# A change to a kernel

A Trainium2 kernel in raw Bass. Each change is traced through the code before it is run; then its result is given, and at the end why.

## The inputs

The reference program's inputs, by name, type and shape:

~~~text
x: float32 [8, 256, 256]
ctx_1024: float32 [8, 77, 256]
L0_attn_Wq: float32 [256, 16, 64]
L0_attn_Wkv_down: float32 [256, 64]
L0_attn_Wk_up: float32 [64, 16, 64]
L0_attn_Wv_up: float32 [64, 16, 64]
L0_attn_Wout: float32 [16, 64, 256]
L0_xattn_q_w: float32 [256, 256]
L0_xattn_q_b: float32 [256]
L0_xattn_kv_w: float32 [512, 256]
L0_xattn_kv_b: float32 [512]
L0_xattn_qn_w: float32 [16]
L0_xattn_qn_b: float32 [16]
L0_xattn_kn_w: float32 [16]
L0_xattn_kn_b: float32 [16]
L0_xattn_out_w: float32 [256, 256]
L0_xattn_out_b: float32 [256]
L0_ffn_gate_w: float32 [8, 256]
L0_ffn_w_gate: float32 [8, 1024, 256]
L0_ffn_w_up: float32 [8, 1024, 256]
L0_ffn_w_down: float32 [8, 256, 1024]
L1_attn_wq: float32 [256, 1024]
L1_attn_wk: float32 [256, 1024]
L1_attn_wv: float32 [256, 1024]
L1_attn_wo: float32 [1024, 256]
L1_attn_rel_emb: float32 [32, 16]
L1_xattn_Wq: float32 [256, 256]
L1_xattn_Wkv: float32 [512, 256]
L1_xattn_Wout: float32 [256, 256]
L1_xattn_bout: float32 [256]
L1_ffn_norm1_w: float32 [256]
L1_ffn_norm2_w: float32 [256]
L1_ffn_wq: float32 [256, 256]
L1_ffn_wk: float32 [256, 256]
L1_ffn_wv: float32 [256, 256]
L1_ffn_wo: float32 [256, 256]
L1_ffn_router_w: float32 [256, 8]
L1_ffn_sh_gate: float32 [256, 512]
L1_ffn_sh_up: float32 [256, 512]
L1_ffn_sh_down: float32 [512, 256]
L1_ffn_e_gate: float32 [8, 256, 512]
L1_ffn_e_up: float32 [8, 256, 512]
L1_ffn_e_down: float32 [8, 512, 256]
~~~

## The kernel

This version passes the check below. Parts that the changes do not touch are left out, as marked.

~~~python
from contextlib import ExitStack
import concourse.bass as bass
from concourse import mybir
F32 = mybir.dt.float32
F32R = mybir.dt.float32r
BF16 = mybir.dt.bfloat16
I32 = mybir.dt.int32
U32 = mybir.dt.uint32
ALU = mybir.AluOpType
ACT = mybir.ActivationFunctionType
AX_X = mybir.AxisListType.X
P = 128
B = 8
S = 256
D = 256
H = 16
TT = S // P
KD = D // P
NT = B * TT
# ... lines 20 to 22 left out
LN_EPS = 1e-5
# ... lines 24 to 26 left out
EULER = 2.718281828459045
def bcast(ap, axis, n):
    ap = ap.unsqueeze(axis)
    shape = list(ap.shape)
    shape[axis] = n
    return ap.broadcast_to(shape)
# ... lines 33 to 41 left out
class Chain:
    def __init__(self, eng, sem, before):
        self.eng, self.sem, self.before, self.n = eng, sem, before, 0
    def done(self, ins):
        ins.then_inc(self.sem, 1)
        self.n += 1
    def wait(self):
        self.eng.wait_ge(self.sem, self.before + self.n)
    def __call__(self, ins):
        self.done(ins)
        self.wait()
def make_constants(nc, ctx):
    ident = ctx.enter_context(nc.sbuf_tensor("ident", [P, P], F32))
# ... lines 55 to 58 left out
    sums = nc.dram_tensor("moe_sums", [B * S + P, D], F32).ap()
    zeroed = ctx.enter_context(nc.semaphore("const_zeroed"))
    made = ctx.enter_context(nc.semaphore("const_made"))
# ... lines 62 to 80 left out
    ident = consts[0]
# ... lines 82 to 94 left out
        def sb(n, shape, dt=F32):
            return ctx.enter_context(nc.sbuf_tensor(f"{name}_{n}", shape, dt))
        sem = Semaphores(nc, name)
        ctx.callback(sem.close)
        xb = sb("xb", [P, RX, TT, D])
        xT = sb("xT", [P, 2, KD, S], F32R)
        cb = sb("cb", [P, CT, D])
        cT = sb("cT", [P, 2, KD, KB + 2], F32R)
        raw = sb("raw", [P, KD, 3 * D])
# ... lines 104 to 109 left out
        top = sb("top", [P, 2, TT, P])
        pT = sb("pT", [P, 2, 4, S])
        ones = sb("ones", [P, 2, 2, HD])
# ... lines 113 to 119 left out
        stats = sb("stats", [P, TT, 6])
        mv = sb("mv", [P, TT, 2])
        rstd = sb("rstd", [P, TT])
# ... lines 123 to 155 left out
        w_centred, w_high, w_ready = sem("w_centred"), sem("w_high"), sem("w_ready")
        w_zeroed = sem("w_zeroed")
        zeroed, rows_set, halves, c_zeroed = sem("zeroed"), sem("rows_set"), sem("halves"), sem("c_zeroed")
# ... lines 159 to 164 left out
        ln_step, rs_asked, rs_done = sem("ln_step"), sem("rs_asked"), sem("rs_done")
# ... lines 166 to 172 left out
        block = ctx.enter_context(nc.Block())
# ... lines 174 to 217 left out
        def bank(what, b):
            return psF[:, NUMBER[what, b] % NF, :]
# ... lines 220 to 759 left out
                dve.tensor_tensor(q, bank(("top",), n)[:, 0:S], q, ALU.add).then_inc(q_shifted, 1)
# ... lines 761 to 885 left out
def narrow_stage(nc, name, kind, consts, x_in, x_out, w, extra_out=None):
    ident = consts[0]
# ... lines 888 to 900 left out
    with ExitStack() as ctx:
        def sb(n, shape, dt=F32):
            return ctx.enter_context(nc.sbuf_tensor(f"{name}_{n}", shape, dt))
        sem = Semaphores(nc, name)
        ctx.callback(sem.close)
        xb = sb("xb", [P, RX, TT, D])
        xT = sb("xT", [P, 2, KD, S], F32R)
        raw = sb("raw", [P, KD, 3 * D])
# ... lines 909 to 913 left out
        top = sb("top", [P, 2, TT, P])
        pT = sb("pT", [P, 2, 4, KT * S])
        ones = sb("ones", [P, 2, 2, HD])
# ... lines 917 to 921 left out
        stats = sb("stats", [P, TT, 6])
        mv = sb("mv", [P, TT, 2])
        rstd = sb("rstd", [P, TT])
# ... lines 925 to 961 left out
            xs = sb("xs", [P, TT, D])
# ... lines 963 to 965 left out
            base = sb("base", [P, TT, D])
        psS = ctx.enter_context(nc.psum_tensor(f"{name}_psS", [P, 2 if ctxed else 4, 512], F32))
# ... lines 968 to 970 left out
        w_in, w_scaled, w_high, w_ready = sem("w_in"), sem("w_scaled"), sem("w_high"), sem("w_ready")
        zeroed, rows_set, halves, c_zeroed = sem("zeroed"), sem("rows_set"), sem("halves"), sem("c_zeroed")
# ... lines 973 to 980 left out
        ln_step, rs_asked, rs_done = sem("ln_step"), sem("rs_asked"), sem("rs_done")
# ... lines 982 to 990 left out
        block = ctx.enter_context(nc.Block())
# ... lines 992 to 1023 left out
        def bank(what, b):
            return psF[:, NUMBER[what, b] % NF, :]
# ... lines 1026 to 1584 left out
                dve.tensor_tensor(q, bank(("top",), n)[:, 0:S], q, ALU.add).then_inc(q_shifted, 1)
# ... lines 1586 to 1688 left out
def wide_stage(nc, name, kind, consts, x_in, x_out, w):
    ident, ident_bf, mask_bf = consts[:3]
# ... lines 1691 to 1698 left out
    RX = 4
    RP = 3
    with ExitStack() as ctx:
        def sb(n, shape, dt=F32):
            return ctx.enter_context(nc.sbuf_tensor(f"{name}_{n}", shape, dt))
        sem = Semaphores(nc, name)
        ctx.callback(sem.close)
        xb = sb("xb", [P, RX, TT, D])
        xT = sb("xT", [P, 2, KD, S], F32R)
        probs = sb("probs", [P, RP, 2, PW])
        nmx = sb("nmx", [P, RP, 2, TT])
        sums = sb("sums", [P, RP, 2, TT])
# ... lines 1711 to 1716 left out
        stats = sb("stats", [P, TT, 6])
        mv = sb("mv", [P, TT, 2])
        rstd = sb("rstd", [P, TT])
# ... lines 1720 to 1730 left out
            wd = sb("wd", [P, 2, KD, P], F32R)
# ... lines 1732 to 1746 left out
            bias = sb("bias", [P, H, 3 * P])
# ... lines 1748 to 1757 left out
        psS = ctx.enter_context(nc.psum_tensor(f"{name}_psS", [P, 4, 512], F32))
# ... lines 1759 to 1773 left out
        ln_step, rs_asked, rs_done, halves = sem("ln_step"), sem("rs_asked"), sem("rs_done"), sem("halves")
        x_ready, x_stored = sem("x_ready"), sem("x_stored")
        block = ctx.enter_context(nc.Block())
# ... lines 1777 to 1989 left out
            def turn(g):
                pe.wait_ge(p_norm, g + 1)
                if g:
                    pe.wait_ge(t_taken, g)
                for j in range(2):
                    for k in range(BLOCKS):
                        at = k if latent else 2 * (k % 2) + k // 2
                        for r in range(2):
                            q = slice(64 * r, 64 * r + 64)
                            n = (j * BLOCKS + k) * 64
                            last = pe.transpose(psT[:, r, n:n + 64], probs[q, g % RP, j, at * P:(at + 1) * P], ident[q, q])
                last.then_inc(t_ready, 1)
# ... lines 2002 to 2120 left out
        def _(dve):
            if latent:
# ... lines 2123 to 2127 left out
                for quarter in range(4):
# ... lines 2129 to 2131 left out
                    ins = dve.tensor_tensor(dst[:, 1, :], psS[:, quarter, :], dst[:, 0, :], ALU.subtract)
# ... lines 2133 to 2137 left out
            else:
                for n, k in ((0, "q"), (1, "k")):
                    dve.wait_ge(pre_high, n + 1)
                    dve.tensor_tensor(wqkv[k][:, 1, :, :].rearrange("p a b -> p (a b)"), raw[k],
                                      wqkv[k][:, 0, :, :].rearrange("p a b -> p (a b)"), ALU.subtract).then_inc(lowered[n], 1)
            def set_bias():
                for h in range(H):
                    dve.wait_ge(pre_ready, h + 2)
                    dve.tensor_copy(bias[:, h, :], psT[:, h % 2, 0:3 * P]).then_inc(bias_made, 1)
            def row_max(g):
                r, slot = g % RP, 2 * (g % 2)
# ... lines 2149 to 2164 left out
            def inverse(g):
                r = g % RP
                dve.wait_ge(p_exp, g + 1)
                dve.reciprocal(rinv[:, r, :, :].rearrange("p h t -> p (h t)"),
                               sums[:, r, :, :].rearrange("p h t -> p (h t)")).then_inc(r_ready, 1)
# ... lines 2170 to 2175 left out
            def out_low(g):
                dve.wait_ge(o_high, g + 1)
                dve.tensor_tensor(oT[:, 1, g % NP, :], psO[:, 0:S], oT[:, 0, g % NP, :], ALU.subtract).then_inc(o_taken, 1)
            def take(what, b):
                if what[0] == "xT":
                    dve.wait_ge(item_high, HIGHS[what, b] + 1)
                    dve.tensor_tensor(xT[:, 1, :, :].rearrange("p c s -> p (c s)"), psF[:],
                                      xT[:, 0, :, :].rearrange("p c s -> p (c s)"), ALU.subtract).then_inc(item_taken, 1)
# ... lines 2184 to 2187 left out
            step = Chain(dve, ln_step, 0)
            def spread(b):
                dve.wait_ge(item_taken, taken(("out",), b))
                for t in range(TT):
                    step.done(dve.bn_stats(stats[:, t, :], y[:, t, :]))
                step.wait()
                for t in range(TT):
                    step.done(dve.bn_aggr(mv[:, t, :], stats[:, t, :]))
                step.wait()
                dve.tensor_scalar(rstd[:], mv[:, :, 1], LN_EPS, None, ALU.add).then_inc(rs_asked, 1)
            def finish(b):
# ... lines 2199 to 2201 left out
                for t in range(TT):
                    last = dve.tensor_scalar(xn[:, t, :], y[:, t, :], mv[:, t, 0:1], rstd[:, t:t + 1],
                                             ALU.subtract, ALU.mult)
# ... lines 2205 to 2218 left out
                if g >= 2:
                    out_low(g - 2)
                if (b, p, 0) in SLOTS:
                    take(*ORDER[SLOTS[b, p, 0]])
                copy_turned(g)
                if (b, p, 1) in SLOTS:
                    take(*ORDER[SLOTS[b, p, 1]])
                if b and p == 3:
                    spread(b - 1)
                if b and p == 5:
                    finish(b - 1)
            out_low(G - 2)
            out_low(G - 1)
# ... lines 2232 to 2285 stand in the diff
        sem = Semaphores(nc, "ec")
        ctx.callback(sem.close)
# ... lines 2288 to 2425 stand in the diff
                        for n, (c, a, b) in enumerate(products):
# ... lines 2427 to 2578 stand in the diff
    FC = F // P
    KT = K * NT
    NR = rows.shape[0] // P
    NG = NT + NR
    RX, RY = 4, 3
    GR = 4
    with ExitStack() as ctx:
        def sb(n, shape, dt=F32):
            return ctx.enter_context(nc.sbuf_tensor(f"moe_{n}", shape, dt))
        sem = Semaphores(nc, "moe")
        ctx.callback(sem.close)
        wts = sb("wts", [P, E + 1, 3, KD * F])
        router = sb("router", [P, KD, E])
        hx = sb("hx", [P, NT, ROW])
        xT = sb("xT", [P, NT, KD, P])
        acc = sb("acc", [P, NT, D])
        xg = sb("xg", [P, RX, ROW])
        gT = sb("gT", [P, 2, KD, P])
        h = sb("h", [P, 2, F])
        hT = sb("hT", [P, 2, FC, P])
# ... lines 2599 to 2601 left out
        iota = sb("iota", [P, E])
# ... lines 2603 to 2605 left out
        euler = sb("euler", [P, NT])
        halves = sb("halves", [P, NT])
# ... lines 2608 to 2610 left out
        hot = sb("hot", [P, K, NT, E])
        r1 = sb("r1", [P, NT])
        top = sb("top", [P, K, NT])
        first = sb("first", [P, NT])
        weight = sb("weight", [P, K, NT])
# ... lines 2616 to 2623 left out
        place_at = sb("place_at", [P, KT], U32)
# ... lines 2625 to 2627 left out
        stats = sb("stats", [P, NT, 6])
        mv = sb("mv", [P, NT, 2])
        rstd = sb("rstd", [P, NT])
        shift = sb("shift", [P, NT])
        psG = ctx.enter_context(nc.psum_tensor("moe_psG", [P, 2, 512], F32))
        psU = ctx.enter_context(nc.psum_tensor("moe_psU", [P, 2, 512], F32))
        psH = ctx.enter_context(nc.psum_tensor("moe_psH", [P, 512], F32))
        psX = ctx.enter_context(nc.psum_tensor("moe_psX", [P, 512], F32))
        psY = ctx.enter_context(nc.psum_tensor("moe_psY", [P, 512], F32))
        psR = ctx.enter_context(nc.psum_tensor("moe_psR", [P, 512], F32))
        router_loaded, shared_loaded, experts_loaded = sem("router_loaded"), sem("shared_loaded"), sem("experts_loaded")
        x_loaded = [sem(f"x_loaded{b}") for b in range(B)]
        base_loaded = sem("base_loaded")
        made, masked, ids_ready = sem("made"), sem("masked"), sem("ids_ready")
        tokens_turned, tokens_ready = sem("tokens_turned"), sem("tokens_ready")
        logits_ready, shifted, exps = sem("logits_ready"), sem("shifted"), sem("exps")
        route, hot_ready, ranks_ready = sem("route"), sem("hot_ready"), sem("ranks_ready")
# ... lines 2645 to 2649 left out
        gate_ready, up_ready, silu_ready, h_ready = sem("gate_ready"), sem("up_ready"), sem("silu_ready"), sem("h_ready")
        h_turned, hT_ready = sem("h_turned"), sem("hT_ready")
        y_ready, y_taken, y_added, base_stored = sem("y_ready"), sem("y_taken"), sem("y_added"), sem("base_stored")
        sums_loaded = [sem(f"sums_loaded{n}") for n in range(NT // GR)]
        ln_step, var_ready, rstd_ready, shift_ready = sem("ln_step"), sem("var_ready"), sem("rstd_ready"), sem("shift_ready")
        out_ready, stored = sem("out_ready"), sem("stored")
        def bank(b):
            return (psG, psU)[b % 2][:, b // 2 % 2, :]
        with nc.Block() as block:
            @block.sync
            def _(sp):
                def load(e, gate, up, down, done):
                    for j, src in enumerate((gate, up, down)):
                        n = KD if j < 2 else FC
                        sp.dma_start(wts[:, e, j, :].rearrange("p (c f) -> p c f", c=n), src).then_inc(done, 16)
# ... lines 2665 to 2759 left out
                def logits(b):
                    pe.wait_ge(tokens_ready, b + 1)
                    for t in range(b * TT, (b + 1) * TT):
                        for c in range(KD):
                            last = pe.matmul(psR[:, t * E:(t + 1) * E], xT[:, t, c, :], router[:, c, :],
                                             start=(c == 0), stop=(c == KD - 1))
                    return last
# ... lines 2767 to 2772 left out
                def turn_rows(j):
                    pe.wait_ge(xg_loaded[j % RX], 16 * (j // RX + 1))
                    if j:
                        pe.wait_ge(gT_ready, j)
                    for c in range(KD):
                        last = pe.transpose(psX[:, c * P:(c + 1) * P], xg[:, j % RX, c * P:(c + 1) * P], ident[:])
                    last.then_inc(xg_turned, 1)
                def up(g, e, x):
                    if g >= 2:
                        pe.wait_ge(h_ready, g - 1)
                    for j, ps, done in ((0, psG, gate_ready), (1, psU, up_ready)):
                        for c in range(KD):
                            last = pe.matmul(ps[:, g % 2, :], x[:, c, :], weights(e, j)[:, c * F:(c + 1) * F],
                                             start=(c == 0), stop=(c == KD - 1))
                        last.then_inc(done, 1)
# ... lines 2788 to 2798 left out
                def down(g, e):
                    pe.wait_ge(hT_ready, g + 1)
                    if g:
                        pe.wait_ge(y_taken, g)
                    for f in range(FC):
                        last = pe.matmul(psY[:, 0:D], hT[:, g % 2, f, :], weights(e, 2)[:, f * D:(f + 1) * D],
                                         start=(f == 0), stop=(f == FC - 1))
                    last.then_inc(y_ready, 1)
# ... lines 2807 to 2939 left out
                def product(g):
                    dve.wait_ge(silu_ready, g + 1)
                    dve.wait_ge(up_ready, g + 1)
                    dve.tensor_tensor(h[:, g % 2, :], h[:, g % 2, :], psU[:, g % 2, :], ALU.mult).then_inc(h_ready, 1)
# ... lines 2944 to 2976 left out
                def center(n):
                    at = slice(GR * n, GR * (n + 1))
                    dve.wait_ge(rstd_ready, n + 1)
                    dve.scalar_tensor_tensor(out=shift[:, at], in0=mv[:, at, 0], scalar=-1.0, in1=rstd[:, at],
                                             op0=ALU.mult, op1=ALU.mult).then_inc(shift_ready, 1)
# ... lines 2982 to 2995 left out
def attention_stage(nc, name, kind, consts, x_in, x_out, w, extra_out=None):
# ... lines 2997 to 3027 left out
        base = nc.dram_tensor("moe_base", [B * S, D], F32).ap()
# ... lines 3029 to 3069 left out
~~~

## The check

Each version is built for the chip and then run in the instruction-level simulator with its race detector on. The run must end, and the outputs must be finite and agree with the reference within bounds. A version can fail by a data race, a semaphore race, a deadlock, NaN or inf, wrong values, a read of memory that it has not written, or a refusal by the build. The simulator fills memory that was never written with NaN and refuses most reads of bytes that still belong to an earlier tile.

## Change 1, to the kernel above

~~~diff
--- before.py
+++ after.py
@@ -2232,54 +2232,17 @@
             take(("out",), B - 1)
             spread(B - 1)
             finish(B - 1)
-def layer_norm_tiles(nc, name, ctx, sem, acc, x_out):
-    F = 4
-    stats = ctx.enter_context(nc.sbuf_tensor(f"{name}_ln_stats", [P, NT, 6], F32))
-    mv = ctx.enter_context(nc.sbuf_tensor(f"{name}_ln_mv", [P, NT, 2], F32))
-    rstd = ctx.enter_context(nc.sbuf_tensor(f"{name}_ln_rstd", [P, NT], F32))
-    halves = ctx.enter_context(nc.sbuf_tensor(f"{name}_ln_halves", [P, NT], F32))
-    step_sem = sem("ln_step")
-    var_ready = sem("ln_var")
-    rstd_ready = sem("ln_rstd_ready")
-    halves_ready = sem("ln_halves_ready")
-    tile_ready = sem("ln_tile")
-    stored = sem("ln_stored")
-    with nc.Block() as block:
-        @block.vector
-        def _(dve):
-            step = Chain(dve, step_sem, 0)
-            for t in range(NT):
-                step.done(dve.bn_stats(stats[:, t, :], acc[:, t, :]))
-            step.wait()
-            for t in range(NT):
-                step.done(dve.bn_aggr(mv[:, t, :], stats[:, t, :]))
-            step.wait()
-            dve.tensor_scalar(rstd[:], mv[:, :, 1], LN_EPS, None, ALU.add).then_inc(var_ready, 1)
-            dve.wait_ge(rstd_ready, 1)
-            for t in range(NT):
-                dve.tensor_scalar(acc[:, t, :], acc[:, t, :], mv[:, t, 0:1], rstd[:, t:t + 1],
-                                  ALU.subtract, ALU.mult).then_inc(tile_ready, 1)
-        @block.gpsimd
-        def _(pool):
-            pool.memset(halves[:], -0.5).then_inc(halves_ready, 1)
-            pool.wait_ge(halves_ready, 1)
-            pool.wait_ge(var_ready, 1)
-            pool.tensor_tensor(rstd[:], rstd[:], halves[:], ALU.pow).then_inc(rstd_ready, 1)
-        @block.sync
-        def _(sp):
-            for n in range(NT // F):
-                sp.wait_ge(tile_ready, F * (n + 1))
-                b = F * n // TT
-                sp.dma_start(x_out[b:b + F // TT, :, :, :].rearrange("b p t d -> p b t d"),
-                             acc[:, F * n:F * (n + 1), :].rearrange("p (b t) d -> p b t d", t=TT)).then_inc(stored, 16)
-            sp.wait_ge(stored, 16 * (NT // F))
 def expert_choice_stage(nc, consts, x_in, x_out, a):
     ident = consts[0]
     E, I = 8, 1024
     K = S // E * 2
     SL = B * K
+    ST = SL // P
     IC = I // P
     BE = B * E
+    GR = NT // ST
+    sums = nc.dram_tensor("ec_sums", [B * S, D], F32).ap()
+    x_rows = x_in.rearrange("b p t d -> b t p d").rearrange("b t p d -> (b t p) d")
     with ExitStack() as ctx:
         def sb(n, shape, dt=F32):
             return ctx.enter_context(nc.sbuf_tensor(f"ec_{n}", shape, dt))
@@ -2288,138 +2251,161 @@
         xt = sb("x", [P, NT, D])
         acc = sb("acc", [P, NT, D])
         gate = sb("gate", [P, KD, E])
-        xT = sb("xT", [P, 2, KD, S])
+        xT = sb("xT", [P, 4, KD, S])
         aff = sb("aff", [P, TT, B, E])
         rowx = sb("rowx", [P, NT])
-        affT = sb("affT", [BE, S])
         work = sb("work", [BE, 2, S])
-        top8 = sb("top8", [BE, 2, 8])
-        ones = sb("ones", [BE, S])
-        slot = sb("slot", [BE, S])
-        slots = sb("slots", [P, TT, B, E])
-        iota = sb("iota", [P, K])
-        euler = sb("euler", [P, NT * E])
-        perm = sb("perm", [P, TT, B, K])
-        gperm = sb("gperm", [P, TT, B, K])
-        gT = sb("gT", [P, TT, B // 2, P])
+        top = sb("top", [BE, K])
+        top_at = sb("top_at", [BE, K], U32)
+        twice = sb("twice", [BE, 2, 2, K])
+        batch_at = sb("batch_at", [P, BE])
+        token = sb("token", [P, BE])
+        token_at = sb("token_at", [P, ST, E], U32)
+        share = sb("share", [P, ST, E])
+        halves = sb("halves", [P, NT])
+        euler = sb("euler", [P, TT, E])
+        xr = sb("xr", [P, 2, ST, D])
         wg = sb("wg", [P, 2, KD, I])
         wu = sb("wu", [P, 2, KD, I])
         wd = sb("wd", [P, 2, IC, D])
         wt = sb("wt", [P, 2, 2, KD, I], F32R)
-        xin = sb("xin", [P, KD, SL])
         xs = sb("xs", [P, 2, KD, SL], F32R)
         sg = sb("sg", [P, 2, SL])
         hT = sb("hT", [P, IC, SL])
-        yk = sb("yk", [P, SL // P, D])
+        yk = sb("yk", [P, 2, ST, D])
+        stats = sb("stats", [P, NT, 6])
+        mv = sb("mv", [P, NT, 2])
+        rstd = sb("rstd", [P, NT])
+        shift = sb("shift", [P, NT])
         psG = ctx.enter_context(nc.psum_tensor("ec_psG", [P, 2, 512], F32))
         psU = ctx.enter_context(nc.psum_tensor("ec_psU", [P, 2, 512], F32))
         psX = ctx.enter_context(nc.psum_tensor("ec_psX", [P, 2, 512], F32))
         psA = ctx.enter_context(nc.psum_tensor("ec_psA", [P, 2, 512], F32))
-        x_loaded, w_loaded = sem("x_loaded"), [sem("w0_loaded"), sem("w1_loaded")]
-        w_high, w_rest, x_high, x_rest = sem("w_high"), sem("w_rest"), sem("x_high"), sem("x_rest")
-        iota_ready = sem("iota_ready")
+        gate_loaded, x_loaded = sem("gate_loaded"), [sem(f"x_loaded{b}") for b in range(B)]
+        up_loaded, down_loaded = [sem("up_loaded0"), sem("up_loaded1")], [sem("down_loaded0"), sem("down_loaded1")]
+        sums_set = sem("sums_set")
         turned, turned_sb = sem("turned"), sem("turned_sb")
-        logits_ready, shifted, exps = sem("logits"), sem("shifted"), sem("exps")
-        aff_ready, affT_ready, slot_ready, slots_turned = (sem("aff_ready"), sem("affT_ready"), sem("slot_ready"),
-                                                           sem("slots_turned"))
-        route = sem("route")
-        perm_ready, gperm_ready = sem("perm_ready"), sem("gperm_ready")
-        misc_ready, misc_taken = sem("misc_ready"), sem("misc_taken")
+        logits_done, shifted, exps = sem("logits_done"), sem("shifted"), sem("exps")
+        aff_ready, affT_ready, made = sem("aff_ready"), sem("affT_ready"), sem("made")
+        route, twice_ready, twice_turned, tokens_ready, shares_ready = (
+            sem("route"), sem("twice_ready"), sem("twice_turned"), sem("tokens_ready"), sem("shares_ready"))
+        rows_loaded = [sem("rows_loaded0"), sem("rows_loaded1")]
+        x_turned, x_high, x_rest = sem("x_turned"), sem("x_high"), sem("x_rest")
+        w_high, w_rest = sem("w_high"), sem("w_rest")
         up_ready, silu_ready, h_ready = sem("up_ready"), sem("silu_ready"), sem("h_ready")
-        sum_ready, sum_taken = sem("sum_ready"), sem("sum_taken")
+        y_ready, y_taken, y_added = sem("y_ready"), sem("y_taken"), sem("y_added")
+        last_added = [sem(f"last_added{s}") for s in range(ST)]
+        sums_loaded = [sem(f"sums_loaded{s}") for s in range(ST)]
+        ln_step, var_ready, rstd_ready, shift_ready = sem("ln_step"), sem("var_ready"), sem("rstd_ready"), sem("shift_ready")
+        out_ready, stored = sem("out_ready"), sem("stored")
         wg_d = a["L0_ffn_w_gate"].rearrange("e (c p) i -> e p c i", p=P)
         wu_d = a["L0_ffn_w_up"].rearrange("e (c p) i -> e p c i", p=P)
         wd_d = a["L0_ffn_w_down"].rearrange("e (c p) d -> e p c d", p=P)
-        def over_experts(eng, prologue, step, epilogue):
-            prologue()
-            step(0, 0, False)
-            step(1, 1, False)
-            with eng.Fori(1, E // 2 - 1) as k:
-                step(k * 2, 0, False)
-                step(k * 2 + 1, 1, False)
-            step(E - 2, 0, False)
-            step(E - 1, 1, True)
-            epilogue()
+        def bank(b):
+            return (psX, psA)[b % 2][:, b // 2 % 2, :]
+        def logit_bank(b):
+            return (psG, psU)[b % 2][:, b // 2 % 2, 0:TT * E]
         with nc.Block() as block:
             @block.sync
             def _(sp):
-                sp.dma_start(gate[:], a["L0_ffn_gate_w"].rearrange("(c p) e -> p c e", p=P)).then_inc(x_loaded, 16)
+                def load_up(e):
+                    sp.dma_start(wg[:, e % 2, :, :], wg_d[e, :, :, :]).then_inc(up_loaded[e % 2], 16)
+                    sp.dma_start(wu[:, e % 2, :, :], wu_d[e, :, :, :]).then_inc(up_loaded[e % 2], 16)
+                def load_down(e):
+                    sp.dma_start(wd[:, e % 2, :, :], wd_d[e, :, :, :]).then_inc(down_loaded[e % 2], 16)
+                sp.dma_start(gate[:], a["L0_ffn_gate_w"].rearrange("(c p) e -> p c e", p=P)).then_inc(gate_loaded, 16)
                 for b in range(B):
-                    sp.dma_start(xt[:, b * TT:(b + 1) * TT, :], x_in[b, :, :, :]).then_inc(x_loaded, 16)
-                for b in range(B):
-                    sp.dma_start(acc[:, b * TT:(b + 1) * TT, :], x_in[b, :, :, :]).then_inc(x_loaded, 16)
-                def load(e, w):
-                    sp.dma_start(wg[:, w, :, :], wg_d[e, :, :, :]).then_inc(w_loaded[w], 16)
-                    sp.dma_start(wu[:, w, :, :], wu_d[e, :, :, :]).then_inc(w_loaded[w], 16)
-                    sp.dma_start(wd[:, w, :, :], wd_d[e, :, :, :]).then_inc(w_loaded[w], 16)
-                load(0, 0)
-                load(1, 1)
-                with sp.Fori(0, E // 2 - 1) as k:
-                    for w in range(2):
-                        sp.wait_ge(misc_ready, k * 12 + (6 * w + 8))
-                        load(k * 2 + (w + 2), w)
+                    sp.dma_start(xt[:, b * TT:(b + 1) * TT, :], x_in[b, :, :, :]).then_inc(x_loaded[b], 16)
+                load_up(0)
+                sp.dma_start(sums.rearrange("(p r) d -> p (r d)", p=P), x_rows.rearrange("(p r) d -> p (r d)", p=P))\
+                    .then_inc(sums_set, 16)
+                load_down(0)
+                load_up(1)
+                load_down(1)
+                for e in range(2, E):
+                    sp.wait_ge(w_rest, 2 * (e - 1))
+                    load_up(e)
+                    sp.wait_ge(y_ready, 2 * (e - 1))
+                    load_down(e)
+                for s in range(ST):
+                    sp.wait_ge(last_added[s], 16)
+                    sp.dma_start(acc[:, GR * s:GR * (s + 1), :],
+                                 sums[GR * s * P:GR * (s + 1) * P, :].rearrange("(t p) d -> p t d", p=P))\
+                        .then_inc(sums_loaded[s], 16)
+                for s in range(ST):
+                    sp.wait_ge(out_ready, GR * (s + 1))
+                    b = GR * s // TT
+                    sp.dma_start(x_out[b:b + GR // TT, :, :, :].rearrange("b p t d -> p b t d"),
+                                 acc[:, GR * s:GR * (s + 1), :].rearrange("p (b t) d -> p b t d", t=TT)).then_inc(stored, 16)
+                sp.wait_ge(stored, 16 * ST)
             @block.gpsimd
             def _(pool):
-                pool.iota(iota[:], pattern=[[1, K]], base=0, channel_multiplier=0,
-                          allow_small_or_imprecise_dtypes=True).then_inc(iota_ready, 1)
-                pool.memset(ones[:], 1.0).then_inc(iota_ready, 1)
-                pool.memset(euler[:], EULER).then_inc(iota_ready, 1)
-                pool.wait_ge(iota_ready, 3)
-                pool.wait_ge(shifted, 1)
-                flat = aff[:].rearrange("p t b e -> p (t b e)")
-                pool.tensor_tensor(flat, euler[:], flat, ALU.pow).then_inc(exps, 1)
-                def weight_rest(e, w):
-                    for j, raw in enumerate((wg, wu)):
-                        pool.wait_ge(w_high, e * 2 + (j + 1))
-                        pool.tensor_tensor(wt[:, 1, j, :, :], raw[:, w, :, :], wt[:, 0, j, :, :], ALU.subtract)\
-                            .then_inc(w_rest, 1)
-                def step(e, w, last):
-                    if not last:
-                        weight_rest(e + 1, 1 - w)
-                over_experts(pool, lambda: weight_rest(0, 0), step, lambda: None)
-            def logits(pe, b):
-                pe.wait_ge(turned_sb, b + 1)
-                for t in range(TT):
-                    at = (t * B + b) * E
-                    for c in range(KD):
-                        last = pe.matmul(psG[:, 0, at:at + E], xT[:, b % 2, c, t * P:(t + 1) * P], gate[:, c, :],
-                                         start=(c == 0), stop=(c == KD - 1))
-                return last
+                pool.iota(batch_at[:], pattern=[[S, B], [0, E]], base=0, channel_multiplier=0,
+                          allow_small_or_imprecise_dtypes=True).then_inc(made, 1)
+                pool.memset(halves[:], -0.5).then_inc(made, 1)
+                pool.memset(euler[:], EULER).then_inc(made, 1)
+                pool.wait_ge(made, 3)
+                for b in range(B):
+                    pool.wait_ge(shifted, b + 1)
+                    pool.tensor_tensor(aff[:, :, b, :], euler[:], aff[:, :, b, :], ALU.pow).then_inc(exps, 1)
+                def gather(e):
+                    if e >= 2:
+                        pool.wait_ge(x_turned, e - 1)
+                    for s in range(ST):
+                        pool.indirect_dma_start(xr[:, e % 2, s, :], None, x_rows,
+                                                bass.IndirectOffsetOnAxis(ap=token_at[:, s, e:e + 1], axis=0))\
+                            .then_inc(rows_loaded[e % 2], 16)
+                def add(e):
+                    if e:
+                        pool.wait_ge(y_added, 16 * ST * e)
+                    else:
+                        pool.wait_ge(sums_set, 16)
+                    for s in range(ST):
+                        pool.wait_ge(y_taken, e * ST + s + 1)
+                        pool.indirect_dma_start(sums, bass.IndirectOffsetOnAxis(ap=token_at[:, s, e:e + 1], axis=0),
+                                                yk[:, e % 2, s, :], None, compute_op=ALU.add)\
+                            .then_inc(y_added if e < E - 1 else last_added[s], 16)
+                pool.wait_ge(tokens_ready, 2)
+                gather(0)
+                gather(1)
+                for e in range(E):
+                    add(e)
+                    if e + 2 < E:
+                        gather(e + 2)
+                for s in range(ST):
+                    pool.wait_ge(var_ready, s + 1)
+                    at = slice(GR * s, GR * (s + 1))
+                    pool.tensor_tensor(rstd[:, at], rstd[:, at], halves[:, at], ALU.pow).then_inc(rstd_ready, 1)
             @block.tensor
             def _(pe):
-                pe.wait_ge(x_loaded, 16 * (2 * B + 1))
-                for b in range(B):
-                    if b >= 2:
-                        pe.wait_ge(turned_sb, b - 1)
+                def turn_batch(b):
+                    pe.wait_ge(x_loaded[b], 16)
+                    if b >= 4:
+                        pe.wait_ge(turned_sb, b - 3)
                     for c in range(KD):
                         for t in range(TT):
-                            last = pe.transpose(psX[:, b % 2, c * S + t * P:c * S + (t + 1) * P],
+                            last = pe.transpose(bank(b)[:, c * S + t * P:c * S + (t + 1) * P],
                                                 xt[:, b * TT + t, c * P:(c + 1) * P], ident[:])
                     last.then_inc(turned, 1)
-                    if b >= 1:
-                        logits(pe, b - 1)
-                logits(pe, B - 1).then_inc(logits_ready, 1)
-                pe.wait_ge(aff_ready, 1)
-                for t in range(TT):
-                    last = pe.transpose(psU[0:BE, 0, t * P:(t + 1) * P],
-                                        aff[:, t, :, :].rearrange("p b e -> p (b e)"), ident[:])
-                last.then_inc(affT_ready, 1)
-                pe.wait_ge(slot_ready, 1)
-                for t in range(TT):
-                    last = pe.transpose(psU[:, 0, t * BE:(t + 1) * BE], slot[:, t * P:(t + 1) * P], ident[:BE, :BE])
-                last.then_inc(slots_turned, 1)
-                def gather(e, m):
-                    pe.wait_ge(perm_ready, e + 1)
+                def logits(b):
+                    pe.wait_ge(turned_sb, b + 1)
+                    if b >= 4:
+                        pe.wait_ge(shifted, b - 3)
+                    for t in range(TT):
+                        for c in range(KD):
+                            last = pe.matmul(logit_bank(b)[:, t * E:(t + 1) * E], xT[:, b % 4, c, t * P:(t + 1) * P], gate[:, c, :],
+                                             start=(c == 0), stop=(c == KD - 1))
+                    last.then_inc(logits_done, 1)
+                def turn_rows(e):
+                    pe.wait_ge(rows_loaded[e % 2], 16 * ST * (e // 2 + 1))
+                    if e:
+                        pe.wait_ge(x_rest, KD * e)
                     for c in range(KD):
-                        if not (isinstance(m, int) and m == 0):
-                            pe.wait_ge(misc_taken, m + c - 1)
-                        for b in range(B):
-                            for t in range(TT):
-                                last = pe.matmul(psX[:, c, b * K:(b + 1) * K], xt[:, b * TT + t, c * P:(c + 1) * P],
-                                                 perm[:, t, b, :], start=(t == 0), stop=(t == TT - 1))
-                        last.then_inc(misc_ready, 1)
-                def up(e, w, i):
-                    if not (isinstance(e, int) and e == 0 and i < 2):
+                        for s in range(ST):
+                            last = pe.transpose(psX[:, c, s * P:(s + 1) * P], xr[:, e % 2, s, c * P:(c + 1) * P], ident[:])
+                    last.then_inc(x_turned, 1)
+                def up(e, i):
+                    if e or i >= 2:
                         pe.wait_ge(h_ready, e * IC + (i - 1))
                     for j, ps in enumerate((psG, psU)):
                         products = [(c, a, b) for c in range(KD) for a, b in ((0, 0), (0, 1), (1, 0))]
@@ -2427,152 +2413,153 @@
                             last = pe.matmul(ps[:, i % 2, :], wt[:, a, j, c, i * P:(i + 1) * P], xs[:, b, c, :],
                                              start=(n == 0), stop=(n == len(products) - 1))
                     last.then_inc(up_ready, 1)
-                def turn(e, m):
-                    pe.wait_ge(gperm_ready, e + 1)
-                    for t in range(TT):
-                        pe.wait_ge(misc_taken, m + t - 1)
-                        for b2 in range(B // 2):
-                            last = pe.transpose(psX[:, t, b2 * P:(b2 + 1) * P],
-                                                gperm[:, t, 2 * b2:2 * b2 + 2, :].rearrange("p b k -> p (b k)"),
-                                                ident[:])
-                        last.then_inc(misc_ready, 1)
-                def down(e, w, m):
-                    pe.wait_ge(h_ready, e * IC + IC)
+                def down(e):
+                    pe.wait_ge(h_ready, (e + 1) * IC)
+                    pe.wait_ge(down_loaded[e % 2], 16 * (e // 2 + 1))
                     for half in range(2):
-                        pe.wait_ge(misc_taken, m + half - 1)
-                        for s in range(2):
-                            st = 2 * half + s
+                        if e:
+                            pe.wait_ge(y_taken, (e - 1) * ST + 2 * half + 2)
+                        for s in (2 * half, 2 * half + 1):
                             for i in range(IC):
-                                last = pe.matmul(psX[:, half, s * D:(s + 1) * D], hT[:, i, st * P:(st + 1) * P],
-                                                 wd[:, w, i, :], start=(i == 0), stop=(i == IC - 1))
-                        last.then_inc(misc_ready, 1)
-                def scatter(e, m):
-                    pe.wait_ge(misc_taken, m)
-                    for b in range(B):
-                        if not (isinstance(e, int) and e == 0 and b < 2):
-                            pe.wait_ge(sum_taken, e * B + (b - 1))
-                        r = K * (b % 2)
-                        for t in range(TT):
-                            last = pe.matmul(psA[:, b % 2, t * D:(t + 1) * D], gT[r:r + K, t, b // 2, :],
-                                             yk[r:r + K, b // 2, :], start=True, stop=True)
-                        last.then_inc(sum_ready, 1)
-                def step(e, w, last):
-                    m = e * 6 + 2
-                    pe.wait_ge(w_loaded[w], e * 24 + (48 - 24 * w))
-                    pe.wait_ge(w_rest, e * 2 + 2)
-                    pe.wait_ge(x_rest, e + 1)
-                    up(e, w, 0)
-                    up(e, w, 1)
-                    if not (isinstance(e, int) and e == 0):
-                        scatter(e - 1, m)
-                    for i in range(2, IC):
-                        up(e, w, i)
-                    turn(e, m)
-                    if not last:
-                        gather(e + 1, m + 2)
-                    down(e, w, m + (2 if last else 4))
-                over_experts(pe, lambda: gather(0, 0), step, lambda: scatter(E - 1, 2 + 6 * E - 2))
+                                last = pe.matmul(psA[:, half, s % 2 * D:(s % 2 + 1) * D], hT[:, i, s * P:(s + 1) * P],
+                                                 wd[:, e % 2, i, :], start=(i == 0), stop=(i == IC - 1))
+                        last.then_inc(y_ready, 1)
+                turn_batch(0)
+                pe.wait_ge(gate_loaded, 16)
+                for b in range(1, B):
+                    turn_batch(b)
+                    logits(b - 1)
+                logits(B - 1)
+                pe.wait_ge(aff_ready, 1)
+                for t in range(TT):
+                    last = pe.transpose(psU[0:BE, 0, t * P:(t + 1) * P],
+                                        aff[:, t, :, :].rearrange("p b e -> p (b e)"), ident[:])
+                last.then_inc(affT_ready, 1)
+                for j in range(2):
+                    pe.wait_ge(twice_ready, j + 1)
+                    pe.transpose(psU[:, 1 - j, 0:BE], twice[:, j, :, :].rearrange("p d k -> p (d k)"),
+                                 ident[:BE, :BE]).then_inc(twice_turned, 1)
+                turn_rows(0)
+                for e in range(E):
+                    pe.wait_ge(w_rest, 2 * e + 2)
+                    pe.wait_ge(x_rest, KD * (e + 1))
+                    if e == 0:
+                        pe.wait_ge(shares_ready, 2)
+                    for i in range(IC):
+                        up(e, i)
+                    if e + 1 < E:
+                        turn_rows(e + 1)
+                    down(e)
             @block.scalar
             def _(act):
                 for b in range(B):
                     act.wait_ge(turned, b + 1)
-                    act.activation(xT[:, b % 2, :, :].rearrange("p c s -> p (c s)"), psX[:, b % 2, :], ACT.Copy)\
-                        .then_inc(turned_sb, 1)
-                def copy(dst, src, m):
-                    act.wait_ge(misc_ready, m + 1)
-                    act.activation(dst, src, ACT.Copy).then_inc(misc_taken, 1)
-                def gather(m):
+                    if b >= 4:
+                        act.wait_ge(logits_done, b - 3)
+                    act.activation(xT[:, b % 4, :, :].rearrange("p c s -> p (c s)"), bank(b), ACT.Copy).then_inc(turned_sb, 1)
+                def weight_high(e):
+                    act.wait_ge(up_loaded[e % 2], 32 * (e // 2 + 1))
+                    for j, raw in enumerate((wg, wu)):
+                        act.activation(wt[:, 0, j, :, :], raw[:, e % 2, :, :], ACT.Copy).then_inc(w_high, 1)
+                def row_high(e):
+                    act.wait_ge(x_turned, e + 1)
                     for c in range(KD):
-                        copy(xin[:, c, :], psX[:, c, :], m + c)
-                def weight_high(e, w, j):
-                    act.activation(wt[:, 0, j, :, :], (wg, wu)[j][:, w, :, :], ACT.Copy).then_inc(w_high, 1)
-                def first_expert():
-                    act.wait_ge(w_loaded[0], 48)
-                    weight_high(0, 0, 0)
-                    weight_high(0, 0, 1)
-                    gather(0)
-                def step(e, w, last):
-                    m = e * 6 + 2
+                        act.activation(xs[:, 0, c, :], psX[:, c, :], ACT.Copy).then_inc(x_high, 1)
+                weight_high(0)
+                row_high(0)
+                for e in range(E):
                     for i in range(IC):
-                        act.wait_ge(up_ready, e * IC + (i + 1))
+                        act.wait_ge(up_ready, e * IC + i + 1)
+                        if e or i >= 2:
+                            act.wait_ge(h_ready, e * IC + i - 1)
                         act.activation(sg[:, i % 2, :], psG[:, i % 2, :], ACT.Silu).then_inc(silu_ready, 1)
-                    for t in range(TT):
-                        copy(gT[:, t, :, :].rearrange("p b s -> p (b s)"), psX[:, t, :], m + t)
-                    if not last:
-                        act.wait_ge(w_loaded[1 - w], e * 24 + (48 + 24 * w))
-                        weight_high(e + 1, 1 - w, 0)
-                        gather(m + 2)
-                        weight_high(e + 1, 1 - w, 1)
-                    for half in range(2):
-                        copy(yk[:, 2 * half:2 * half + 2, :].rearrange("p s d -> p (s d)"), psX[:, half, :],
-                             m + (half + (2 if last else 4)))
-                over_experts(act, first_expert, step, lambda: None)
+                    if e + 1 < E:
+                        row_high(e + 1)
+                        weight_high(e + 1)
+                    if e >= 2:
+                        act.wait_ge(y_added, 16 * ST * (e - 1))
+                    for s in range(ST):
+                        act.wait_ge(y_ready, 2 * e + s // 2 + 1)
+                        act.activation(yk[:, e % 2, s, :], psA[:, s // 2, s % 2 * D:(s % 2 + 1) * D], ACT.Copy,
+                                       scale=share[:, s, e:e + 1]).then_inc(y_taken, 1)
+                for s in range(ST):
+                    act.wait_ge(shift_ready, s + 1)
+                    for t in range(GR * s, GR * (s + 1)):
+                        act.activation(acc[:, t, :], acc[:, t, :], ACT.Identity, bias=shift[:, t:t + 1],
+                                       scale=rstd[:, t:t + 1]).then_inc(out_ready, 1)
             @block.vector
             def _(dve):
                 ch = Chain(dve, route, 0)
-                dve.wait_ge(iota_ready, 3)
-                dve.wait_ge(logits_ready, 1)
+                def weight_rest(e):
+                    for j, raw in enumerate((wg, wu)):
+                        dve.wait_ge(w_high, 2 * e + j + 1)
+                        dve.tensor_tensor(wt[:, 1, j, :, :], raw[:, e % 2, :, :], wt[:, 0, j, :, :], ALU.subtract)\
+                            .then_inc(w_rest, 1)
+                def row_rest(e):
+                    for c in range(KD):
+                        dve.wait_ge(x_high, KD * e + c + 1)
+                        dve.tensor_tensor(xs[:, 1, c, :], psX[:, c, :], xs[:, 0, c, :], ALU.subtract).then_inc(x_rest, 1)
+                for b in range(B):
+                    dve.wait_ge(logits_done, b + 1)
+                    lg = logit_bank(b).rearrange("p (t e) -> p t e", e=E)
+                    at = slice(b * TT, (b + 1) * TT)
+                    ch(dve.tensor_reduce(rowx[:, at], lg, AX_X, ALU.max, negate=True))
+                    dve.tensor_tensor(aff[:, :, b, :], lg, bcast(rowx[:, at], 2, E), ALU.add).then_inc(shifted, 1)
+                dve.wait_ge(made, 3)
+                dve.wait_ge(exps, B)
                 flat = aff[:].rearrange("p t b e -> p (t b) e")
-                lg = psG[:, 0, 0:NT * E].rearrange("p (r e) -> p r e", e=E)
-                ch(dve.tensor_reduce(rowx[:], lg, AX_X, ALU.max, negate=True))
-                dve.tensor_tensor(flat, lg, bcast(rowx[:], 2, E), ALU.add).then_inc(shifted, 1)
-                dve.wait_ge(exps, 1)
                 ch(dve.tensor_reduce(rowx[:], flat, AX_X, ALU.add))
                 ch(dve.reciprocal(rowx[:], rowx[:]))
                 dve.tensor_tensor(flat, flat, bcast(rowx[:], 2, E), ALU.mult).then_inc(aff_ready, 1)
                 dve.wait_ge(affT_ready, 1)
                 ch(dve.tensor_copy(work[:, 0, :], psU[0:BE, 0, 0:S]))
                 for r in range(K // 8):
-                    ch(dve.max(top8[:, r % 2, :], work[:, r % 2, :]))
-                    ch(dve.match_replace(work[:, 1 - r % 2, :], top8[:, r % 2, :], work[:, r % 2, :], -1.0))
-                chosen = work[:, 1, :]
-                ch(dve.tensor_scalar(chosen, work[:, 0, :], 0.0, None, ALU.is_lt))
-                ch(dve.tensor_tensor_scan(slot[:], ones[:], chosen, 0.0, ALU.mult, ALU.add))
-                ch(dve.tensor_tensor(slot[:], slot[:], chosen, ALU.mult))
-                dve.tensor_scalar(slot[:], slot[:], 1.0, None, ALU.subtract).then_inc(slot_ready, 1)
-                dve.wait_ge(slots_turned, 1)
-                ch(dve.tensor_copy(slots[:].rearrange("p t b e -> p (t b e)"), psU[:, 0, 0:TT * BE]))
-                def one_hot(e):
-                    dve.tensor_tensor(perm[:].rearrange("p t b k -> p (t b) k"), bcast(iota[:], 1, NT),
-                                      bcast(slots[:].rearrange("p t b e -> p (t b) e")[:, :, e], 2, K),
-                                      ALU.is_equal).then_inc(perm_ready, 1)
-                def split_tokens(e, m):
-                    dve.wait_ge(misc_taken, m)
-                    dve.tensor_copy(xs[:, 0, :, :], xin[:]).then_inc(x_high, 1)
-                    dve.wait_ge(x_high, e + 1)
-                    dve.tensor_tensor(xs[:, 1, :, :], xin[:], xs[:, 0, :, :], ALU.subtract).then_inc(x_rest, 1)
-                def first_expert():
-                    one_hot(0)
-                    split_tokens(0, KD)
-                def product(e, i):
-                    dve.wait_ge(silu_ready, e * IC + (i + 1))
-                    dve.tensor_tensor(hT[:, i, :], sg[:, i % 2, :], psU[:, i % 2, :], ALU.mult).then_inc(h_ready, 1)
-                def add(e):
-                    for b in range(B):
-                        dve.wait_ge(sum_ready, e * B + (b + 1))
-                        if not (isinstance(e, int) and e == 0):
-                            dve.wait_ge(sum_taken, e * B + (b + 1 - B))
-                        dst = acc[:, b * TT:(b + 1) * TT, :].rearrange("p t d -> p (t d)")
-                        dve.tensor_tensor(dst, dst, psA[:, b % 2, :], ALU.add).then_inc(sum_taken, 1)
-                def step(e, w, last):
-                    product(e, 0)
-                    product(e, 1)
-                    dve.wait_ge(perm_ready, e + 1)
-                    dve.tensor_tensor(gperm[:].rearrange("p t b k -> p (t b) k"),
-                                      perm[:].rearrange("p t b k -> p (t b) k"),
-                                      bcast(aff[:].rearrange("p t b e -> p (t b) e")[:, :, e], 2, K),
-                                      ALU.mult).then_inc(gperm_ready, 1)
-                    if not last:
-                        dve.wait_ge(gperm_ready, e + 1)
-                        one_hot(e + 1)
-                    if not (isinstance(e, int) and e == 0):
-                        add(e - 1)
-                    for i in range(2, IC):
-                        product(e, i)
-                    if not last:
-                        split_tokens(e + 1, e * 6 + (4 + KD))
-                over_experts(dve, first_expert, step, lambda: add(E - 1))
-        layer_norm_tiles(nc, "ec", ctx, sem, acc, x_out)
+                    best = top[:, 8 * r:8 * (r + 1)]
+                    ch(dve.max(best, work[:, r % 2, :]))
+                    ch.done(dve.max_index(top_at[:, 8 * r:8 * (r + 1)], best, work[:, r % 2, :]))
+                    ch(dve.match_replace(work[:, 1 - r % 2, :], best, work[:, r % 2, :], -1.0))
+                dve.tensor_copy(twice[:, 0, :, :], bcast(top_at[:], 1, 2)).then_inc(twice_ready, 1)
+                dve.tensor_copy(twice[:, 1, :, :], bcast(top[:], 1, 2)).then_inc(twice_ready, 1)
+                dve.wait_ge(twice_turned, 1)
+                ch(dve.tensor_tensor(token[:], psU[:, 1, 0:BE], batch_at[:], ALU.add))
+                for h in range(2):
+                    at = slice(h * K, (h + 1) * K)
+                    dve.tensor_copy(token_at[at, :, :], token[at, :].rearrange("p (s h e) -> p s h e", h=2, e=E)[:, :, h, :])\
+                        .then_inc(tokens_ready, 1)
+                dve.wait_ge(twice_turned, 2)
+                for h in range(2):
+                    at = slice(h * K, (h + 1) * K)
+                    dve.tensor_copy(share[at, :, :],
+                                    psU[at, 0, 0:BE].rearrange("p (s h e) -> p s h e", h=2, e=E)[:, :, h, :])\
+                        .then_inc(shares_ready, 1)
+                weight_rest(0)
+                row_rest(0)
+                for e in range(E):
+                    for i in range(IC):
+                        dve.wait_ge(silu_ready, e * IC + i + 1)
+                        dve.tensor_tensor(hT[:, i, :], sg[:, i % 2, :], psU[:, i % 2, :], ALU.mult).then_inc(h_ready, 1)
+                    if e + 1 < E:
+                        row_rest(e + 1)
+                        weight_rest(e + 1)
+                def center(s):
+                    at = slice(GR * s, GR * (s + 1))
+                    dve.wait_ge(rstd_ready, s + 1)
+                    dve.scalar_tensor_tensor(out=shift[:, at], in0=mv[:, at, 0], scalar=-1.0, in1=rstd[:, at],
+                                             op0=ALU.mult, op1=ALU.mult).then_inc(shift_ready, 1)
+                step = Chain(dve, ln_step, 0)
+                for s in range(ST):
+                    at = slice(GR * s, GR * (s + 1))
+                    dve.wait_ge(sums_loaded[s], 16)
+                    for t in range(GR * s, GR * (s + 1)):
+                        step.done(dve.bn_stats(stats[:, t, :], acc[:, t, :]))
+                    step.wait()
+                    for t in range(GR * s, GR * (s + 1)):
+                        step.done(dve.bn_aggr(mv[:, t, :], stats[:, t, :]))
+                    step.wait()
+                    dve.tensor_scalar(rstd[:, at], mv[:, at, 1], LN_EPS, None, ALU.add).then_inc(var_ready, 1)
+                    if s:
+                        center(s - 1)
+                center(ST - 1)
 def moe_stage(nc, consts, x_in, base_in, x_out, a):
     ident, blank, rows, sums = consts[0], consts[3], consts[4], consts[5]
     E, F, K = 8, 512, 2
~~~

### Trace

1. The diff by hunk.
   - `layer_norm_tiles` goes. New sizes are ST = 4 and GR = 4, with DRAM `ec_sums` and view `x_rows`.
   - SBUF: `xT` gets 4 slots. One-hot buffers and `xin` go. `top`, `top_at`, `twice`, `token`, `token_at`, `share`, `xr`, a two-slot `yk` and norm tiles arrive.
   - Semaphores are replaced, and the Fori loops are unrolled.
   - SP: weight loads, the copy into `sums`, reloads, stores. Pool: iota, pow, indirect gather, indirect add. PE, ACT and DVE: routing, expert products, layer norm.

2. Sizes: K = 64, SL = 512, IC = 8, BE = 64, NT = 16. SBUF per partition: six 16384-byte buffers (x, acc, wg, wu, wd, hT) make 98304, wt 32768, four of 8192 (xT, xr, xs, yk) 32768, sg 4096, work 2048, and small ones near 3.7 KiB. That is about 170 KiB against roughly 208 KiB, and four two-bank PSUM tensors fill 8 banks.

3. Can the turn phase overwrite a live bank or slot? `bank(b)` cycles psX[0], psA[0], psX[1], psA[1]. At b = 4 `pe.wait_ge(turned_sb, b - 3)` asks 1, so batch 0 is copied; b = 7 asks 4. ACT at b = 4 waits `logits_done` 1 before rewriting slot 0 of xT. Logits of b = 4 return to psG[0] and wait `shifted` 1, after DVE's read. Closed.

4. Softmax: DVE writes `aff[:, :, b, :]`, Pool's pow waits `shifted` b+1 and increments `exps`, and DVE waits `exps` 8. Pool waits `made` 3 before using `euler`. The reduce, reciprocal and multiply are chained through `ch`, and every `aff` byte has been written.

5. Top-k: each round, `ch(dve.max(...))` completes before `max_index` reads `best`. `ch.done` counts `max_index`, and the following `ch` waits for both. Round r+1 overwrites the half that `max_index` read only after that wait. Rounds 0 to 7 fill all 64 columns of `top` and `top_at`.

6. Is the index layout right? `twice[:, j]` is [64, 128], so the transpose gives [128, 64] with partition d*64+k and column b*8+e. `batch_at` adds 256*b by the pattern [[256, 8], [0, 8]]. The half h copy takes column (2s+h)*8+e for partitions 64h to 64h+63. Thus token_at[p, s, e] lies in rows 512s to 512s+511. The row order (b t p) matches `work` columns t*P+p. DVE's operands in each half start on the same partition, 0 or 64.

7. Do the psU reuses collide? affT uses bank 0, read into `work` before `twice_ready`. Transpose j = 0 writes bank 1, and j = 1 writes bank 0 while DVE reads bank 1, so the banks differ. PE waits `shares_ready` 2 before `up(0, 0)`, after all psU reads. That wait also orders `share` for ACT through `up_ready`.

8. Can the view merge? `x_rows` needs t and p to merge, and `x_in` is built in left-out lines. The token-contiguous order cannot be confirmed there; the verdict does not rest on a refusal.

9. Gather: `gather(0)` and `gather(1)` follow `tokens_ready` 2. `gather(2)` waits `x_turned` 1, so slot 0 of `xr` is free. `turn_rows(e)` waits 64*(e//2+1) on its parity semaphore: 64 at e = 0, 128 at e = 2, 256 at e = 7. Four DMAs share it, but the full total is awaited, and the next set starts only after `x_turned`. The Trainium skill's DMA page warns about partial counts filled by a later DMA; the totals prevent that.

10. Row split: ACT copies psX[:, c] to xs[:, 0], and DVE subtracts after `x_high` 2e+c+1. ACT may be on bank 1 while DVE reads bank 0, which are different banks. PE rewrites psX for e after `x_rest` 2e. ACT overwrites xs and wt for e+1 only after `up_ready` 8(e+1), when all up matmuls of e are finished.

11. Weight loads: `load_up(2)` waits `w_rest` 2, so both high and rest have consumed slot 0. `load_down(2)` waits `y_ready` 2, after down(0). At e = 7 the waits are 12 and 12, and weight_rest(5) and down(5) supply exactly those. PE waits `down_loaded` itself, and ACT waits 32*(e//2+1) for the two up loads.

12. Expert inner loop: `up(e, i)` waits `h_ready` 8e+i-1, freeing parity i-2; `sg` has the same wait. Does DVE overwrite hT(e+1) while down(e) reads it? It waits for silu of up(e+1, 0), issued after down(e). The tensor-engine page says matmuls complete in program order, so this closes.

13. Down: half 0 uses psA[0], and for e = 1 it waits `y_taken` 2; half 1 waits 4. ACT waits `y_ready` 2e+1 or 2e+2. For e = 2 it waits `y_added` 64, meaning all four adds of e = 0 have finished with yk slot 0; e = 7 waits 384, supplied by adds 0 to 5.

14. Is there a cycle? Pool issues add(e), then gather(e+2). PE's turn_rows(e+1) needs gather(e+1), issued after add(e-1), which needs only `y_taken` from e-1. ACT performs row_high(e+1) and weight_high(e+1) before yk(e); PE does turn_rows(e+1) before down(e), and load_up(e+1) needs only `w_rest` 2e. All are earlier events, so no cycle remains.

15. Do accumulates overlap? The DMA page says an accumulate beside another access of the same bytes loses data. add(0) waits `sums_set` and add(e) waits 64e, so experts are serial. The four adds of one e hit disjoint 512-row ranges, and within one DMA the chosen indices are distinct for untied values. Add 7 increments `last_added[s]`, and SP reloads group s after 16. The add for s = 1 may be in flight while group 0 loads, but step 6 puts its rows elsewhere. A checker that took the whole of `sums` as the footprint would object; real addresses do not overlap.

16. Norm: bn_stats follows `sums_loaded[s]`, and the chain orders stats and mv. Pool's pow follows `var_ready`, center follows `rstd_ready`, ACT follows `shift_ready`, and stores follow `out_ready` 4(s+1). The affine rstd*x - mean*rstd equals the removed form. The final wait of 64 covers all stores.

17. The traced counts and layouts agree. The riskiest new access is the last accumulates beside the group reloads, closed by `sp.wait_ge(last_added[s], 16)` together with the batch split in `token_at`. The residual risks are the `x_rows` merge and how indirect footprints are judged. A pass is forecast.

Verdict before the run: it passes the check (chance of passing: 77 in 100).

### Result

The version passed the check. It also gave the right result on a Trainium2 chip.

## Why change 1 passed

A near version failed with a data race:

~~~text
PsumBankConflict: PSUM bank conflict (core 0): DVE READ(ec_psU) and the earlier PE WRITE(ec_psU) both use PSUM bank 3, partitions 0-31, and nothing orders them: the earlier instruction is PE instruction #3563 and engine DVE is only synchronized with PE instructions through #3562.
Prior Instruction I-8294 :  PE Matmult wait:S[ec_twice_ready]>=2 out=[dt.float32@ec_psU_set+576:[[1024, 128], [1, 64]]] in=[dt.float32@ident_set:[[128, 64], [1, 64]], dt.float32@ec_twice_set+128:[[256, 64], [1, 128]]] start_tensor_calc=True stop_tensor_calc=True is_transpose=True tile_size=(64, 128) tile_position=(0, 0)  update:S[ec_twice_turned]++1
[cut]
~~~

From that version to this one (the hunks that bear on the fault; 6 others are left out):

~~~diff
--- before.py
+++ after.py
@@ -2430,5 +2438,5 @@
                 for j in range(2):
                     pe.wait_ge(twice_ready, j + 1)
-                    pe.transpose(psU[:, 1, j * BE:(j + 1) * BE], twice[:, j, :, :].rearrange("p d k -> p (d k)"),
+                    pe.transpose(psU[:, 1 - j, 0:BE], twice[:, j, :, :].rearrange("p d k -> p (d k)"),
                                  ident[:BE, :BE]).then_inc(twice_turned, 1)
                 turn_rows(0)
@@ -2524,5 +2531,5 @@
                     at = slice(h * K, (h + 1) * K)
                     dve.tensor_copy(share[at, :, :],
-                                    psU[at, 1, BE:2 * BE].rearrange("p (s h e) -> p s h e", h=2, e=E)[:, :, h, :])\
+                                    psU[at, 0, 0:BE].rearrange("p (s h e) -> p s h e", h=2, e=E)[:, :, h, :])\
                         .then_inc(shares_ready, 1)
                 weight_rest(0)
~~~

The easiest place to break is PE's pair of `twice` transposes. DVE adds `batch_at` to the first result after only `dve.wait_ge(twice_turned, 1)`, so the second transpose may run during that read. This version writes `psU[:, 1 - j, 0:BE]`: j = 0 lands in bank 1 of psU and j = 1 in bank 0, and `share` is read from `psU[at, 0, 0:BE]` after `twice_turned` 2.

The near version wrote both into `psU[:, 1, ...]`. Its message names the PE write waiting `ec_twice_ready` >= 2, at `ec_psU_set+576`, which is 512 + 64, the j = 1 half of that bank. The DVE read is likely the `token` add, since the printed `share` copy follows a wait for 2. Columns 0 to 63 and 64 to 127 are disjoint, yet the message counts the bank. The PSUM page states the same rule: two engines on one bank and quadrant must be ordered, whatever the address.

Moving j = 1 to bank 0 is safe too. Its previous reader, the copy into `work`, completes through `ch` before `twice_ready`. A chip run of the near version is not run.

The trace in hindsight. The forecast was right. Step 7 decided it: j = 1 writes bank 0 "while DVE reads bank 1". Step 17 instead ranked the last accumulates as riskiest.

Step 14 is false: add(e-1) "needs only `y_taken` from e-1". It also waits `y_added` 64(e-1), or `sums_set` when e = 1. Its "needs only `w_rest` 2e" is false as well: SP first issues `load_down(e)` behind `y_ready` 2(e-1) when e >= 2. All these are earlier events, so no cycle follows.

Step 8 rested on left-out lines; the build accepted the `x_rows` merge. The check and the chip run also settle the footprint doubt of step 15 for this input. Tied affinities are not shown.

To carry over. When two PE results are consumed by DVE after separate semaphore counts, check that the later result is not written to the PSUM bank the first read still uses, even at disjoint columns.
